# A change to a kernel

A Trainium2 kernel in raw Bass. Each change is traced through the code before it is run; then its result is given, and at the end why.

## The inputs

From the reference program:

~~~python
kernel_name = 'mk_xattn_ffn_d2_seqx_r4_dac6b2'
~~~

The reference program's inputs, by name, type and shape:

~~~text
x: float32 [16, 100, 256]
ctx_1024: float32 [16, 361, 256]
mask_BxS_ff1: float32 [16, 100]
mask_BxS2_ik0: int32 [16, 361]
L0_xattn_Wq: float32 [256, 1024]
L0_xattn_Wkv: float32 [256, 2048]
L0_xattn_Wout: float32 [1024, 256]
L0_xattn_bout: float32 [256]
L0_ffn_W_gate_router: float32 [256, 8]
L0_ffn_expert_bias: float32 [8]
L0_ffn_Wg: float32 [8, 256, 192]
L0_ffn_Wu: float32 [8, 256, 192]
L0_ffn_Wd: float32 [8, 192, 256]
L0_ffn_Wg_s: float32 [256, 192]
L0_ffn_Wu_s: float32 [256, 192]
L0_ffn_Wd_s: float32 [192, 256]
L1_xattn_Ws: float32 [256, 256]
L1_xattn_W: float32 [256, 256]
L1_xattn_w: float32 [256, 1]
L1_xattn_b: float32 [1, 256]
L1_xattn_Wcw: float32 [1, 256]
L1_xattn_bcw: float32 [1]
L1_xattn_Wcb: float32 [1, 256]
L1_xattn_bcb: float32 [1]
L1_ffn_w_gate: float32 [1024, 256]
L1_ffn_w_up: float32 [1024, 256]
L1_ffn_w_down: float32 [256, 1024]
~~~

## The kernel

This version passes the check below. Parts that the changes do not touch are left out, as marked.

~~~python
import concourse.bass as bass
from concourse import mybir
from contextlib import ExitStack
def kernel_body(
    nc, x_in, ctx_t, mask_in, wq_in, wkv_in, wout_in, bout_in, wr_in, ebias_in,
    wg_in, wu_in, wd_in, ws_in, w_in, wvec_in, b_in, wcw_in, bcw_in, wcb_in, bcb_in,
    fg_in, fu_in, fd_in, out,
):
    fp32 = mybir.dt.float32
    bf16 = mybir.dt.bfloat16
    f32r = mybir.dt.float32r
    i32 = mybir.dt.int32
# ... lines 13 to 15 left out
    ds = bass.ds
    B, S, D = x_in.shape
    C = ctx_t.shape[2]
    P = 128
    KD = D // P
# ... lines 21 to 24 left out
    NJ = (C + S - 1) // S
# ... lines 26 to 29 left out
    FT = F * (E + 1)
# ... lines 31 to 37 left out
    HALF = 4
    HALVES = 4
    UNIT = HALVES * HALF
    NU = (C + UNIT - 1) // UNIT
    CP = NU * UNIT
# ... lines 43 to 46 left out
    NP = B // 2
    NB = 4
    BC = (C + NB - 1) // NB
    CE = NB * BC
# ... lines 51 to 53 left out
    with ctx:
        def sb(name, shape, dt=fp32):
            return ctx.enter_context(nc.sbuf_tensor(name, shape, dt))
        def sem(name):
            return ctx.enter_context(nc.semaphore(name))
# ... lines 59 to 64 left out
        with ExitStack() as first:
            plain = {n: first.enter_context(nc.sbuf_tensor(n, [P, z], fp32)) for n, z in regions}
        rounded = {n: ctx.enter_context(nc.sbuf_tensor(n + "_r", [P, z], f32r)) for n, z in regions}
# ... lines 68 to 70 left out
        ctxb, ctx_lo = [m["ctxb"][:, :].rearrange("p (a k c) -> p a k c", a=2, k=KD) for m in (plain, rounded)]
        x = sb("x", [S, B, D])
        ident = sb("ident", [P, P])
        ident16 = sb("ident16", [P, P], bf16)
        ones = sb("ones", [P, P])
        headsel = sb("headsel", [P, 2, 4])
        simT = sb("simT", [P, C])
        half = sb("half", [S, B])
        stats = sb("stats", [S, B, 6])
# ... lines 80 to 85 stand in the diff
        ctx_hi = spare_r[:, 4096:4096 + 2 * KD * CE].rearrange("p (a k c) -> p a k c", a=2, k=KD)
        moe_hi = [spare_r[:, KD * FT * m:KD * FT * (m + 1)].rearrange("p (k n) -> p k n", k=KD) for m in range(2)]
        featT = spare[:, 0:3200].rearrange("p (k n) -> p k n", k=KD)
        xq = spare[:, 3200:4800].bitcast(bf16).rearrange("p (k n) -> p k n", k=KD)
        fq = spare[:, 4800:7872].bitcast(bf16).rearrange("p (m n) -> p m n", m=3)
        wq = att_w[:, 0:2048].rearrange("p (k n) -> p k n", k=KD)
        wkv = att_w[:, 2048:6144].rearrange("p (k n) -> p k n", k=KD)
        wq_lo = att_w_r[:, 0:2048].rearrange("p (k n) -> p k n", k=KD)
        wkv_lo = att_w_r[:, 2048:6144].rearrange("p (k n) -> p k n", k=KD)
# ... lines 95 to 100 left out
        moe_lo = [big_r[:, KD * FT * m:KD * FT * (m + 1)].rearrange("p (k n) -> p k n", k=KD) for m in range(2)]
# ... lines 102 to 111 left out
        wq_hi = work_r[:, 0:2048].rearrange("p (k n) -> p k n", k=KD)
# ... lines 113 to 136 left out
        wsx = sb("wsx", [P, KD, D])
# ... lines 138 to 143 left out
        wcrep = sb("wcrep", [P, 2, KD, S])
# ... lines 145 to 147 left out
        kflag = sb("kflag", [B, NU])
        kdown = sb("kdown", [B, NU])
        kdowni = sb("kdowni", [B, NU], i32)
        kcount = sb("kcount", [B, 2])
        rowf = sb("rowf", [1, 6, B])
        table = sb("table", [1, 3, B], i32)
        maskb = sb("maskb", [S, 2, C], i32)
        sm = sb("sm", [S, 10])
        fsc = sb("fsc", [P, 4, 3])
        amax = sb("amax", [S, 4, B])
        alpha = sb("alpha", [S, 2, B])
        hm = sb("hm", [S, 2, 4])
        xl = att_w[0:S, 0:B * D].rearrange("p (b d) -> p b d", b=B)
        psum = ctx.enter_context(nc.psum_tensor("psum", [P, 8, G], fp32))
        bank = [psum[:, i, :] for i in range(8)]
# ... lines 163 to 169 stand in the diff
            "a_chain e_in e_done w_in w_done x3_rdy "
            "fw_mean fw_bc fw_chain fw_rdy fg_mm fu_mm fs_done fh_chain hq_rdy hT_mm hT_ev fo_mm x4_rdy h_used "
            "c_in c_done ctx_x cnt_mm cnt_in d8 al_rdy").split():
            s[name] = sem(name)
        lns = [{k: sem(f"ln{n}_{k}") for k in ("stat", "rstd", "x", "T", "ev", "lo", "ch", "pch")} for n in range(4)]
        block = ctx.enter_context(nc.Block())
        def sum_of(b, par, u, hf):
            return (zt[hf], featT[:, :, ds(b * S, S)].unsqueeze(2).broadcast_to([P, KD, HALF, S]),
# ... lines 178 to 186 stand in the diff
            n = [0]
            def link(ins):
                n[0] += 1
                ins.then_inc(sm_, 1)
                eng.wait_ge(sm_, base + n[0])
            return link
        def f32(ap):
# ... lines 194 to 201 left out
        def ln_stats(dve, n, b):
            dve.bn_stats(row(stats, b), row(x, b)).then_inc(lns[n]["ch"], 1)
        def ln_vector(dve, n):
# ... lines 205 to 210 left out
            for b in range(B):
                dve.wait_ge(q["ch"], b + 1)
                dve.bn_aggr(meanvar[:, b, :], stats[:, b, :]).then_inc(q["stat"], 1)
            dve.wait_ge(q["stat"], B)
            dve.wait_ge(q["rstd"], 1)
            if n == 3:
                with dve.Fori(0, B) as b:
                    dve.tensor_scalar(row(xl, b), row(x, b),
                                      meanvar[:, ds(b, 1), 0:1].rearrange("p a s -> p (a s)"), rstd[:, ds(b, 1)],
                                      ALU.subtract, ALU.mult).then_inc(q["ch"], 1)
                dve.wait_ge(q["ch"], 2 * B)
                link = chain(dve, q["ch"], 2 * B)
# ... lines 223 to 225 left out
                link(dve.tensor_scalar(amax[:, 2, :], amax[:, 2, :], 127.0, None, ALU.mult))
                link(dve.tensor_scalar(amax[:, 1, :], amax[:, 1, :], 1.0 / 127.0, None, ALU.mult))
                with dve.Fori(0, NP) as i:
                    for par in range(2):
                        b = 2 * i + par
                        xb = row(xl, b)
                        base = 2 * B + 5 + 4 * i + 2 * par
                        dve.tensor_scalar(xb, xb, amax[:, 2, ds(b, 1)], 127.0, ALU.mult, ALU.min).then_inc(q["ch"], 1)
                        dve.wait_ge(q["ch"], base + 1)
                        dve.tensor_scalar(xb, xb, -128.0, ROUND, ALU.max, ALU.add).then_inc(q["ch"], 1)
                        dve.wait_ge(q["ch"], base + 2)
                        dve.wait_ge(q["T"], b + 1)
                        dve.tensor_scalar(lnN[:, par, :], xb, ROUND, None, ALU.subtract).then_inc(q["x"], 1)
            else:
                def normalise(b, par):
                    dve.wait_ge(q["T"], b + 1)
                    dve.tensor_scalar(lnN[:, par, :], row(x, b),
                                      meanvar[:, ds(b, 1), 0:1].rearrange("p a s -> p (a s)"), rstd[:, ds(b, 1)],
                                      ALU.subtract, ALU.mult).then_inc(q["x"], 1)
                def low_part(b, par):
# ... lines 246 to 248 left out
                    dve.tensor_tensor(lnT_lo[n][:, :, ds(b * S, S)],
                                      bank[6 + par][:, 0:KD * S].rearrange("p (k s) -> p k s", k=KD),
                                      f32(lnT_hi[:, :, ds(b * S, S)]), ALU.subtract).then_inc(q["lo"], 1)
                if n < 2:
                    dve.sem_inc(q["lo"], 2)
                normalise(0, 0)
                normalise(1, 1)
                with dve.Fori(0, NP - 1) as i:
# ... lines 257 to 261 left out
        def ln_gpsimd(pool, n):
            q = lns[n]
            pool.wait_ge(q["stat"], B)
            pool.tensor_scalar(vareps[:, :], meanvar[:, :, 1], EPS, None, ALU.add).then_inc(q["pch"], 1)
            pool.wait_ge(q["pch"], 1)
            pool.tensor_tensor(rstd[:, :], vareps[:, :], half[:, :], ALU.pow).then_inc(q["rstd"], 1)
        def ln_tensor(pe, n):
            q = lns[n]
            pe.sem_inc(q["T"], 2)
            with pe.Fori(0, NP) as i:
# ... lines 272 to 279 left out
        def ln_scalar(act, n):
            q = lns[n]
            dst = xq if n == 3 else lnT if n == 2 else lnT_hi
            act.sem_inc(q["ev"], 2)
            with act.Fori(0, NP) as i:
                for par in range(2):
                    b = 2 * i + par
                    act.wait_ge(q["T"], b + 3)
                    act.activation(dst[:, :, ds(b * S, S)],
                                   bank[6 + par][:, 0:KD * S].rearrange("p (k s) -> p k s", k=KD),
                                   ACT.Copy).then_inc(q["ev"], 1)
        def ln_done(eng, n):
            eng.wait_ge(lns[n]["lo" if n < 2 else "ev"], B + 2)
        @block.sync
        def _(sp):
# ... lines 295 to 298 left out
            def load_ctx(b, par, used, count):
                if used is not None:
                    sp.wait_ge(used, count)
                sp.dma_start(ctxb[:, par, :, PC:CE], ctx_t[ds(b, 1), :, :].rearrange("a (k p) c -> p (a k) c", p=P)
# ... lines 303 to 306 left out
            with sp.Fori(1, NP) as i:
                for par in range(2):
                    load_ctx(2 * i + par, par, s["k_mm"], HC // 2 * (2 * i + par - 1))
            sp.wait_ge(s["k_mm"], HC // 2 * B)
            load_ctx(0, 0, None, 0)
            load_ctx(1, 1, None, 0)
            sp.wait_ge(s["prod_rdy"], B * (HC // 2) + 2)
            sp.dma_start(wg, wg_in.rearrange("(k p) n -> p k n", p=P)).then_inc(s["ld_gu"], 16)
            sp.dma_start(wu, wu_in.rearrange("(k p) n -> p k n", p=P)).then_inc(s["ld_gu"], 16)
            with sp.Fori(1, NP) as i:
# ... lines 317 to 322 left out
            def load_mask(b, par):
                sp.dma_start(maskb[:, par, :], mask_in[ds(b, 1), :].broadcast_to([S, C])
# ... lines 325 to 332 left out
            with sp.Fori(1, NP) as i:
# ... lines 334 to 338 left out
            with sp.Fori(0, NP) as i:
                sp.wait_ge(s["x4_rdy"], 2 * i + 4)
                sp.dma_start(out[ds(2 * i, 2)].rearrange("b s d -> s b d"), x[:, ds(2 * i, 2), :]).then_inc(s["st_out"], 16)
            sp.wait_ge(s["st_out"], 16 * NP)
        @block.gpsimd
        def _(pool):
# ... lines 345 to 363 left out
            pool.memset(headsel[DH:P, 0, 1:2], 1.0).then_inc(s["const"], 1)
# ... lines 365 to 380 left out
            pool.wait_ge(s["const"], 1)
            for par in range(2):
                link(pool.memset(f32(ctx_lo[:, par, :, 0:PC]), 0.0))
                last = pool.memset(f32(ctx_hi[:, par, :, 0:PC]), 0.0)
                last.then_inc(s["pad_rdy"], 1)
            pool.wait_ge(s["pad_rdy"], 2)
            pool.wait_ge(s["wq_hi"], 1)
            pool.tensor_tensor(wq_lo, wq, f32(wq_hi), ALU.subtract).then_inc(s["wq_lo"], 1)
# ... lines 389 to 393 left out
            pool.wait_ge(s["wkv_hi"], 1)
            pool.tensor_tensor(wkv_lo[:, :, 0:INNER], wkv[:, :, 0:INNER], f32(wk_hi), ALU.subtract).then_inc(s["wkv_lo"], 1)
            pool.wait_ge(s["wkv_hi"], 2)
            def ctx_low(n, par):
                pool.wait_ge(s["ctx_hi"], n + 1)
                pool.tensor_tensor(ctx_lo[:, par, :, PC:CE], ctxb[:, par, :, PC:CE], f32(ctx_hi[:, par, :, PC:CE]),
                                   ALU.subtract).then_inc(s["ctx_lo"], 1)
            ctx_low(0, 0)
            pool.tensor_tensor(wkv_lo[:, :, INNER:], wkv[:, :, INNER:], f32(wv_hi), ALU.subtract).then_inc(s["wkv_lo"], 1)
# ... lines 403 to 408 left out
            pool.sem_inc(s["pv_done"], 2)
            def sum_keys(b, par):
                for j in range(1, NJ):
# ... lines 412 to 415 left out
                    pool.tensor_tensor(pacc[par][0:n, :], pacc[par][0:n, :], ptmp[(par * (NJ - 1) + j - 1) % 2][0:n, :],
                                       ALU.add).then_inc(s["pv_done"], 1)
# ... lines 418 to 424 left out
            for m, wgt in enumerate((wg, wu)):
                pool.wait_ge(s["moe_hi"], m + 1)
                pool.tensor_tensor(moe_lo[m], wgt, f32(moe_hi[m]), ALU.subtract).then_inc(s["moe_lo"], 1)
            ln_gpsimd(pool, 2)
            ln_gpsimd(pool, 3)
        @block.tensor
        def _(pe):
# ... lines 432 to 434 left out
            pe.wait_ge(s["wq_lo"], 1)
            with pe.Fori(0, NT) as t:
                for c in range(HC):
                    pe.wait_ge(s["q_ev"], t * HC + c + 1)
                    by_parts(pe, bank[c % 2][:, 0:N4],
                             [[w_[:, k, c * P:(c + 1) * P] for k in range(KD)] for w_ in (wq_hi, wq_lo)],
                             [[l_[:, k, ds(t * N4, N4)] for k in range(KD)] for l_ in (lnT_hi, lnT_lo[0])]
                             ).then_inc(s["q_ready"], 1)
# ... lines 443 to 446 left out
            pe.wait_ge(s["wkv_lo"], 1)
            pe.wait_ge(s["const"], 1)
            pe.wait_ge(s["q_ev"], NT * HC + 2)
            def sims(b, par, m, turn):
                pe.wait_ge(s["prod_rdy"], (HC // 2) * b + m + 3)
                if m == 0:
                    pe.wait_ge(s["st_ev"], b + 1)
# ... lines 454 to 458 left out
                last.then_inc(s["sim_mm"], 1)
                if m == 1 and turn:
                    turn_sims(b - 1)
            def turn_sims(b):
                pe.wait_ge(s["st_ev"], b + 3)
                pe.wait_ge(s["sim_ev"], b + 1)
                for j in range(NJ):
                    last = pe.transpose(bank[6][0:JR[j], j * P:(j + 1) * P], simT[:, j * S:j * S + JR[j]], ident[:, :])
                last.then_inc(s["sim_tp"], 1)
            pe.wait_ge(s["sim_zero"], 2)
            pe.sem_inc(s["sim_mm"], 2)
            def keys(b, par, m):
                if m == 0:
                    pe.wait_ge(s["ctx_lo"], b + 1)
                pe.wait_ge(s["prod_rdy"], (HC // 2) * b + m + 1)
                for u in range(2):
                    c = 2 * m + u
                    last = by_parts(pe, bank[2 * (m % 2) + u][:, 0:CE],
                                    [[w_[:, k, c * P:(c + 1) * P] for k in range(KD)] for w_ in (wk_hi, wkv_lo)],
                                    [[c_[:, par, k, :] for k in range(KD)] for c_ in (ctx_hi, ctx_lo)])
                last.then_inc(s["k_mm"], 1)
# ... lines 480 to 488 left out
            with pe.Fori(0, NP - 1) as i:
# ... lines 490 to 493 left out
            pe.wait_ge(s["sim_ev"], B + 1)
            def values(b, par):
                pe.wait_ge(s["ctx_lo"], B + b + 1)
                for j in range(NJ):
                    pe.wait_ge(s["v_used"], NJ * b + j + 1)
                    for n in range(2):
                        last = by_parts(pe, bank[2 * (j % 2) + n][0:JR[j], :],
                                        [[c_[:, par, k, PC + j * S:PC + j * S + JR[j]] for k in range(KD)] for c_ in (ctx_hi, ctx_lo)],
                                        [[wv_hi[:, k, n * G:(n + 1) * G] for k in range(KD)],
                                         [wkv_lo[:, k, INNER + n * G:INNER + (n + 1) * G] for k in range(KD)]])
                    last.then_inc(s["v_mm"], 1)
            def project(b, par):
                pe.wait_ge(s["pv_done"], (NJ - 1) * (b + 1) + 2)
                for c in range(HC):
                    if c % 4 == 0:
                        pe.wait_ge(s["tp_ev"], 2 * b + c // 4 + 1)
                    last = pe.transpose(bank[4 + c // 4][:, (c % 4) * S:(c % 4 + 1) * S],
                                        pacc[par][:, c * P:(c + 1) * P], ident[0:S, 0:S])
                    if c % 4 == 3:
                        last.then_inc(s["tp_done"], 1)
                pe.wait_ge(s["tp_ev"], 2 * b + 4)
                pe.wait_ge(s["x1_rdy"], b + 1)
                for c in range(HC):
                    last = pe.matmul(bank[6 + par][0:S, 0:D], oT[:, c, :], wout[:, c, :],
                                     start=(c == 0), stop=(c == HC - 1))
                last.then_inc(s["o_mm"], 1)
            pe.wait_ge(s["ld_wout"], 16)
            pe.sem_inc(s["tp_done"], 4)
            pe.sem_inc(s["o_mm"], 1)
            pe.wait_ge(s["wkv_lo"], 2)
            values(0, 0)
            with pe.Fori(0, NP - 1) as i:
                for par in range(2):
                    b = 2 * i + par
                    values(b + 1, 1 - par)
                    project(b, par)
            values(B - 1, 1)
            project(B - 2, 0)
            project(B - 1, 1)
# ... lines 533 to 541 left out
            pe.wait_ge(s["moe_lo"], 2)
            with pe.Fori(0, NT) as t:
                for c in range(FC):
                    w = min(P, FT - c * P)
                    before = pe.to_reg(t * FC + c + 1)
# ... lines 547 to 549 left out
                    for bk, hi, lo in ((0, moe_hi[0], moe_lo[0]), (2, moe_hi[1], moe_lo[1])):
                        last = by_parts(pe, bank[bk + c % 2][0:w, 0:N4],
                                        [[w_[:, k, c * P:c * P + w] for k in range(KD)] for w_ in (hi, lo)],
                                        [[l_[:, k, ds(t * N4, N4)] for k in range(KD)] for l_ in (lnT_hi, lnT_lo[1])])
# ... lines 554 to 566 left out
            ln_tensor(pe, 2)
            ln_done(pe, 2)
            with pe.Fori(0, NT) as t:
                for m in range(KD):
                    pe.wait_ge(s["f_ev"], t * KD + m + 1)
                    for k in range(KD):
                        last = pe.matmul(bank[m][:, 0:N4], wx[:, k, m * P:(m + 1) * P], lnT[:, k, ds(t * N4, N4)],
# ... lines 574 to 584 stand in the diff
                        for k in range(KD):
# ... lines 586 to 600 stand in the diff
                    pe.wait_ge(s["row_ev"], unit + 1)
                for k in range(KD):
                    n = 32 * (KD * (h % 2) + k)
                    last = pe.matmul(bank[4][n:n + 2, 0:HALF * S], wpair[:, k, 1 - h // 2:3 - h // 2],
                                     ht[h][:, k, :, :], start=(h < 2), stop=(h >= 2), skip_group_check=True)
                last.then_inc(s["rho_mm"], 1)
            def turn_logits(unit, u, par):
                pe.wait_ge(s["row_ev"], unit + 2)
                turned = bank[6 + par][0:S, 0:CP].rearrange("p (u h t) -> p u t h", h=HALVES, t=HALF)
                for t in range(HALF):
# ... lines 611 to 625 stand in the diff
            pe.wait_ge(s["rho_zero"], 1)
            pe.wait_ge(s["c_done"], 1)
# ... lines 628 to 644 stand in the diff
            pe.wait_ge(s["fw_rdy"], 9)
            pe.sem_inc(s["hT_mm"], 1)
            pe.sem_inc(s["fo_mm"], 1)
            def up(b):
                for hf in range(2):
                    for m, (bk, used) in enumerate(((0, "fs_done"), (2, "h_used"))):
                        pe.wait_ge(s[used], 2 * b + hf + 1)
                        for k in range(KD):
                            last = pe.matmul(bank[bk + hf][0:S, :], xq[:, k, ds(b * S, S)],
# ... lines 654 to 670 left out
            with pe.Fori(0, NP - 1) as i:
# ... lines 672 to 677 left out
        @block.scalar
        def _(act):
            act.wait_ge(s["const"], 1)
            act.activation(sm[:, 9:10], half[:, 0:1], ACT.Copy).then_inc(s["act_set"], 1)
            act.wait_ge(s["act_set"], 1)
            act.wait_ge(s["ld_wq"], 16)
            act.activation(wq_hi, wq, ACT.Copy).then_inc(s["wq_hi"], 1)
            ln_scalar(act, 0)
            act.sem_inc(s["q_ev"], 2)
            with act.Fori(0, NT) as t:
                for c in range(HC):
                    act.wait_ge(s["q_ready"], t * HC + c + 1)
                    act.activation(qT[:, c, ds(t * N4, N4)], bank[c % 2][:, 0:N4], ACT.Copy, scale=DH ** -0.5
                                   ).then_inc(s["q_ev"], 1)
            act.sem_inc(s["st_ev"], 2)
            def ctx_high(i, par):
                act.wait_ge(s[f"ld_ctx{par}"], 16 * i + 16)
                act.activation(ctx_hi[:, par, :, PC:CE], ctxb[:, par, :, PC:CE], ACT.Copy).then_inc(s["ctx_hi"], 1)
            def sims_rows(b, par):
                act.wait_ge(s["sim_mm"], (HC // 2) * (b + 1) + 2)
                act.wait_ge(s["sim_ev"], b + 1)
                act.activation(simT[:, :], bank[4 + par][:, 0:C], ACT.Copy).then_inc(s["st_ev"], 1)
            with act.Fori(0, NP - 1) as i:
# ... lines 701 to 705 left out
            ctx_high(NP, 0)
            ctx_high(NP, 1)
            act.wait_ge(s["max_sub"], 1)
            act.activation(sim[:, :, :, :], sim[:, :, :, :], ACT.Exp).then_inc(s["exp_done"], 1)
            act.sem_inc(s["tp_ev"], 2)
# ... lines 711 to 717 left out
            with act.Fori(0, NP - 1) as i:
                for par in range(2):
                    ctx_high(NP + i + 1, par)
# ... lines 721 to 724 left out
            for m, wgt in enumerate((wg, wu)):
                act.activation(moe_hi[m], wgt, ACT.Copy).then_inc(s["moe_hi"], 1)
# ... lines 727 to 731 left out
            act.activation(sm[:, 9:10], half[:, 0:1], ACT.Silu).then_inc(s["act_set"], 1)
            act.wait_ge(s["act_set"], 2)
            with act.Fori(0, NT) as t:
                for c in range(FC):
                    w = min(P, FT - c * P)
                    act.wait_ge(s["g_mm"], t * FC + c + 1)
                    act.wait_ge(s["h_rdy"], t * FC + c + 1)
# ... lines 739 to 744 stand in the diff
            act.sem_inc(s["t_done"], HALVES * (NU + 1))
            act.wait_ge(s["ld_misc"], 16 * 11)
            with act.Fori(0, NT) as t:
                for m in range(KD):
                    act.wait_ge(s["f_mm"], t * KD + m + 1)
                    act.activation(featT[:, m, ds(t * N4, N4)], bank[m][:, 0:N4], ACT.Identity, bias=bcol[:, m:m + 1]
                                   ).then_inc(s["f_ev"], 1)
            def copy_blocks(block, copy, done):
                with act.If_lt(act.to_reg(block), NB - 1):
                    with act.Fori(block, NB - 1) as j:
                        copy(j)
                copy(NB - 1).then_inc(s[done], 1)
            def copy_txt(b, par, block):
                this = act.to_reg(b + 1)
                act.wait_ge(s["tab_rdy"], 1)
                act.wait_ge(s["t_mm"], this)
                copy_blocks(block, lambda j: act.activation(txtT[par][:, :, ds(j * BC + PAD - PC, BC)],
                                                            psum[:, 0:KD, ds(j * BC, BC)], ACT.Copy), "t_ev")
            def copy_cw(b, par, block):
                this = act.to_reg(b + 1)
                act.wait_ge(s["tab_rdy"], 1)
                act.wait_ge(s["ctx_x"], this)
                copy_blocks(block, lambda j: act.activation(cwb[par][:, :, ds(j * BC, BC)],
                                                            psum[0:S, 2:4, ds(j * BC, BC)], ACT.Copy), "cw_ev")
            def copy_rows(unit):
                act.wait_ge(s["rho_mm"], HALVES * unit + 2 * HALVES)
                act.wait_ge(s["rho_tp"], unit + 1)
                act.activation(lrow, bank[4][:, 0:HALF * S], ACT.Copy).then_inc(s["row_ev"], 1)
            def tanhs(first, ends):
                with act.Fori(first, NU) as u:
                    for h in range(HALVES):
                        q = HALVES * (ends + u) + h
# ... lines 777 to 779 left out
                        if h == 0:
                            copy_rows(ends + u - 1)
            def exps(b):
                act.wait_ge(s["e_in"], b + 3)
                act.activation(ee[:, :], rho[:, 1, :], ACT.Exp, bias=sm[:, 0:1], accum_out=sm[:, 1:2]
                               ).then_inc(s["e_done"], 1)
            def weights(b):
                act.wait_ge(s["w_in"], b + 1)
                for m in range(2):
# ... lines 789 to 794 stand in the diff
                block = block_of(act, b)
                units = units_of(act, b)
                copy_txt(b, b, block)
                copy_cw(b, b, block)
                tanhs(*units)
            with act.Fori(0, NP - 1) as i:
                for par in range(2):
                    b = 2 * i + par
                    block = block_of(act, b + 2)
                    units = units_of(act, b + 2)
                    exps(b)
                    copy_txt(b + 2, par, block)
# ... lines 807 to 814 stand in the diff
                weights(b)
            ln_scalar(act, 3)
            act.wait_ge(s["al_rdy"], 2)
            act.sem_inc(s["fs_done"], 2)
            act.sem_inc(s["hT_ev"], 1)
            def gate(b, par):
                for hf in range(2):
                    this = act.to_reg(2 * b + hf + 1)
                    act.wait_ge(s["al_rdy"], 2)
                    act.wait_ge(s["fg_mm"], this)
                    act.wait_ge(s["h_used"], this)
                    act.activation(g2[par][:, hf * G:(hf + 1) * G], bank[hf][0:S, :], ACT.Silu,
                                   scale=alpha[:, 0, ds(b, 1)]).then_inc(s["fs_done"], 1)
# ... lines 828 to 833 left out
            with act.Fori(0, NP - 1) as i:
# ... lines 835 to 840 left out
        @block.vector
        def _(dve):
            ln_vector(dve, 0)
            link = chain(dve, s["tab_chain"])
            dve.wait_ge(s["ld_mrow"], 16)
            dve.wait_ge(s["const"], 1)
# ... lines 847 to 849 left out
            link(dve.tensor_tensor(kflag[:, :], kflag[:, :], kdown[:, :], ALU.mult))
            link(dve.tensor_reduce(kcount[:, 0:1], kflag[:, :], AX.X, ALU.max))
            link(dve.tensor_scalar(mnz[:, :], mrow[:, :], 0.0, None, ALU.is_gt))
            link(dve.tensor_reduce(kcount[:, 1:2], mnz[:, :], AX.X, ALU.max))
            dve.tensor_scalar(kcount[:, 0:1], kcount[:, 0:1], 1.0, None, ALU.max).then_inc(s["cnt_in"], 1)
            dve.tensor_copy(ident16[:, :], ident[:, :]).then_inc(s["d8"], 1)
            dve.tensor_copy(down8[:, :], down8i[:, :]).then_inc(s["d8"], 1)
# ... lines 857 to 863 stand in the diff
                link(dve.tensor_scalar(rowf[:, 4, :], rowf[:, 2, :], float(UNIT), float(j * BC + PAD - PC), ALU.mult, ALU.is_ge))
# ... lines 865 to 872 stand in the diff
            dve.memset(wpair[:, :, :], 0.0).then_inc(s["wp_rdy"], 1)
            dve.wait_ge(s["wp_rdy"], 1)
            dve.tensor_copy(wpair[:, :, 1], wvec[:, :]).then_inc(s["wp_rdy"], 1)
            dve.wait_ge(s["ld_wkv"], 16)
            dve.tensor_copy(wk_hi, wkv[:, :, 0:INNER]).then_inc(s["wkv_hi"], 1)
            for n in range(2):
                dve.wait_ge(s[f"ld_ctx{n}"], 16)
                dve.tensor_copy(ctx_hi[:, n, :, PC:CE], ctxb[:, n, :, PC:CE]).then_inc(s["ctx_hi"], 1)
            dve.tensor_copy(wv_hi, wkv[:, :, INNER:]).then_inc(s["wkv_hi"], 1)
            dve.memset(sim[:, :, NJ - 1, :], NEG).then_inc(s["s_chain"], 1)
            dve.wait_ge(s["s_chain"], 1)
            for n in (4, 5):
                dve.memset(bank[n][:, 0:C], 0.0).then_inc(s["sim_zero"], 1)
            dve.sem_inc(s["prod_rdy"], 2)
            dve.sem_inc(s["sim_ev"], 1)
            dve.wait_ge(s["q_ev"], NT * HC + 2)
            def products(b, m):
                g = (HC // 2) * b + m
                k2 = psum[:, 2 * (m % 2):2 * (m % 2) + 2, PC:CE]
                dve.wait_ge(s["k_mm"], g + 1)
                dve.wait_ge(s["sim_mm"], g + 1)
                q2 = qT[:, 2 * m:2 * m + 2, ds(b * S, S)]
                dve.tensor_tensor(prod[m % 2][:, :, 0:JF * S].rearrange("p u (j s) -> p u j s", s=S),
                                  k2[:, :, 0:JF * S].rearrange("p u (j s) -> p u j s", s=S),
                                  q2.unsqueeze(2).broadcast_to([P, 2, JF, S]), ALU.mult)
                dve.tensor_tensor(prod[m % 2][:, :, JF * S:C], k2[:, :, JF * S:C],
                                  qT[:, 2 * m:2 * m + 2, ds(b * S, C - JF * S)], ALU.mult).then_inc(s["prod_rdy"], 1)
            def copy_sims(b):
                dve.wait_ge(s["sim_tp"], b + 1)
                turned = bank[6].rearrange("p (j q r) -> p j q r", j=NJ, q=4)
                rows = row(sim.rearrange("p b j h -> p b (j h)"), b).rearrange("p (j h) -> p j h", j=NJ)
                for n, j0, j1 in ((S, 0, JF), (JR[-1], JF, NJ)):
                    for r in range(2):
                        last = dve.tensor_copy(rows[0:n, j0:j1, 8 * r:8 * r + 8].rearrange("p j (q h) -> p j q h", h=2),
                                               turned[0:n, j0:j1, :, 2 * r:2 * r + 2])
                last.then_inc(s["sim_ev"], 1)
            for m in range(HC // 2):
                products(0, m)
            with dve.Fori(1, B) as b:
# ... lines 912 to 915 left out
            link = chain(dve, s["s_chain"], 1)
            dve.wait_ge(s["sim_ev"], B + 1)
            link(dve.tensor_reduce(smax[:, :, :], sim[:, :, :, :].rearrange("p b j h -> p b h j"), AX.X, ALU.max))
            dve.tensor_tensor(sim[:, :, :, :], sim[:, :, :, :], smax[:, :, :].unsqueeze(2).broadcast_to([S, B, NJ, H]),
                              ALU.subtract).then_inc(s["max_sub"], 1)
            dve.wait_ge(s["exp_done"], 1)
            link(dve.tensor_reduce(ssum[:, :, :], sim[:, :, :, :].rearrange("p b j h -> p b h j"), AX.X, ALU.add))
            link(dve.reciprocal(ssum[:, :, :], ssum[:, :, :]))
            link(dve.tensor_tensor(sim[:, :, :, :], sim[:, :, :, :], ssum[:, :, :].unsqueeze(2).broadcast_to([S, B, NJ, H]),
                                   ALU.mult))
            dve.sem_inc(s["v_used"], 2)
            dve.sem_inc(s["x1_rdy"], 2)
            def weigh_v(b, par):
                for j in range(NJ):
# ... lines 930 to 937 left out
                    ins = dve.tensor_tensor(dst[0:n, :].rearrange("p (h d) -> p h d", h=H),
                                            psum[0:n, 2 * (j % 2):2 * (j % 2) + 2, :].rearrange("p w (h d) -> p (w h) d", d=DH),
                                            sim[0:n, ds(b, 1), j, :].rearrange("p a h -> p (a h)").unsqueeze(2).broadcast_to([n, H, DH]),
                                            ALU.mult)
                    ins.then_inc(s["v_used"], 1)
            def residual1(b, par):
                dve.wait_ge(s["o_mm"], b + 2)
                dve.tensor_tensor(row(x, b), bank[6 + par][0:S, 0:D], row(x, b), ALU.add).then_inc(s["x1_rdy"], 1)
# ... lines 946 to 949 left out
            with dve.Fori(0, NP - 1) as i:
# ... lines 951 to 958 left out
            link = chain(dve, s["r_chain"])
# ... lines 960 to 965 left out
            link(dve.tensor_tensor(biased, score, ebias[:, :].unsqueeze(1).broadcast_to([S, B, E]), ALU.add))
            for n, pick in enumerate((one, two)):
                link(dve.tensor_reduce(best, biased, AX.X, ALU.max))
                link(dve.tensor_tensor(hit, biased, each(best), ALU.is_equal))
                link(dve.tensor_tensor(hit, hit, down8[:, :].unsqueeze(1).broadcast_to([S, B, E]), ALU.mult))
                link(dve.tensor_reduce(order, hit, AX.X, ALU.max))
                link(dve.tensor_tensor(pick, hit, each(order), ALU.is_equal))
                if n == 0:
                    link(dve.scalar_tensor_tensor(biased, pick, NEG, biased, ALU.mult, ALU.add))
            link(dve.tensor_tensor(w, one, two, ALU.add))
            link(dve.tensor_tensor(w, w, score, ALU.mult))
            link(dve.tensor_reduce(total, w, AX.X, ALU.add))
            link(dve.tensor_scalar(total, total, 1e-20, None, ALU.add))
            link(dve.reciprocal(total, total))
            link(dve.tensor_tensor(gate_w[:, :, :], w, each(total), ALU.mult))
            dve.sem_inc(s["h_rdy"], 2)
            dve.sem_inc(s["d_used"], 4)
            with dve.Fori(0, NT) as t:
                for c in range(FC):
                    w_ = min(P, FT - c * P)
                    dve.wait_ge(s["silu_done"], t * FC + c + 1)
                    dve.tensor_tensor(hT[0:w_, c, :], sg[0:w_, c % 2, :], bank[2 + c % 2][0:w_, 0:N4], ALU.mult
                                      ).then_inc(s["h_rdy"], 1)
                for lb in range(TB):
                    b = t * TB + lb
                    for n, e in enumerate([E] + list(range(E))):
# ... lines 992 to 995 left out
                        if e == E:
                            ins = dve.tensor_tensor(row(x, b), pd, row(x, b), ALU.add)
                        else:
                            ins = dve.scalar_tensor_tensor(row(x, b), pd, gate_w[:, ds(b, 1), e], row(x, b),
                                                           ALU.mult, ALU.add)
# ... lines 1001 to 1005 left out
            for m in range(3):
                dve.tensor_reduce(fsc[:, 0, m:m + 1], fw[m], AX.X, ALU.add, apply_absolute_value=True).then_inc(s["fw_mean"], 1)
            ln_vector(dve, 2)
            link = chain(dve, s["fw_chain"])
            dve.wait_ge(s["fw_bc"], 1)
            link(dve.tensor_scalar(fsc[:, 1, :], bank[7][:, 0:3], 1.0 / (D * FI), 1e-5, ALU.mult, ALU.max))
            link(dve.reciprocal(fsc[:, 2, :], fsc[:, 1, :]))
            qlink = chain(dve, s["fw_rdy"])
            for m in range(3):
                qlink(dve.tensor_scalar(fw[m], fw[m], fsc[:, 2, m:m + 1], 1.0, ALU.mult, ALU.min))
                qlink(dve.tensor_scalar(fw[m], fw[m], -1.0, ROUND, ALU.max, ALU.add))
                qlink(dve.tensor_scalar(fq[:, m, :], fw[m], ROUND, None, ALU.subtract))
            dve.wait_ge(s["f_ev"], NT * KD + 2)
            for par in range(2):
# ... lines 1020 to 1027 stand in the diff
                this = dve.to_reg(b + 2)
                dve.wait_ge(s["tab_rdy"], 1)
                dve.wait_ge(s["t_ev"], this)
                with dve.Fori(first, NU) as u:
                    for h in range(HALVES):
# ... lines 1033 to 1046 stand in the diff
                                              ALU.mult, ALU.add))
# ... lines 1048 to 1054 stand in the diff
                                              scalar=0.0, op0=ALU.mult, op1=ALU.add, accum_out=sm[:, 2:3]))
# ... lines 1056 to 1094 stand in the diff
                dve.tensor_scalar(alpha[:, m, :], amax[:, 1, :], fsc[0:S, 1, m:m + 1], None, ALU.mult).then_inc(s["al_rdy"], 1)
            dve.wait_ge(s["al_rdy"], 2)
            dve.sem_inc(s["h_used"], 2)
            dve.sem_inc(s["x4_rdy"], 2)
            NH = 7
            def hidden(b, par):
                link = chain(dve, s["fh_chain"], NH * b)
                for hf in range(2):
                    dve.wait_ge(s["fu_mm"], 2 * b + hf + 1)
                    dve.wait_ge(s["fs_done"], 2 * b + hf + 3)
                    dve.scalar_tensor_tensor(h2[par][:, hf * G:(hf + 1) * G], bank[2 + hf][0:S, :], alpha[:, 1, ds(b, 1)],
                                             g2[par][:, hf * G:(hf + 1) * G], ALU.mult, ALU.mult).then_inc(s["h_used"], 1)
# ... lines 1107 to 1111 left out
                link(dve.tensor_scalar(m[:, 1:2], m[:, 1:2], 127.0, None, ALU.mult))
                link(dve.tensor_scalar(m[:, 2:3], m[:, 0:1], 1.0 / 127.0, fsc[0:S, 1, 2:3], ALU.mult, ALU.mult))
                link(dve.tensor_scalar(h2[par], h2[par], m[:, 1:2], 127.0, ALU.mult, ALU.min))
                link(dve.tensor_scalar(h2[par], h2[par], -128.0, ROUND, ALU.max, ALU.add))
                dve.wait_ge(s["hT_mm"], b + 1)
                dve.tensor_scalar(hq, h2[par], ROUND, None, ALU.subtract).then_inc(s["hq_rdy"], 1)
            def residual4(b, par):
                dve.wait_ge(s["fo_mm"], b + 2)
                dve.scalar_tensor_tensor(row(x, b), bank[6 + par][0:S, 0:D], hm[:, par, 2:3], row(x, b),
                                         ALU.mult, ALU.add).then_inc(s["x4_rdy"], 1)
            hidden(0, 0)
            with dve.Fori(0, NP - 1) as i:
# ... lines 1124 to 1162 left out
~~~

## The check

Each version is built for the chip and then run in the instruction-level simulator with its race detector on. The run must end, and the outputs must be finite and agree with the reference within bounds. A version can fail by a data race, a semaphore race, a deadlock, NaN or inf, wrong values, a read of memory that it has not written, or a refusal by the build. The simulator fills memory that was never written with NaN and refuses most reads of bytes that still belong to an earlier tile.

## Change 1, to the kernel above

~~~diff
--- before.py
+++ after.py
@@ -80,6 +80,7 @@
         meanvar = sb("meanvar", [S, B, 2])
         vareps = sb("vareps", [S, B])
         rstd = sb("rstd", [S, B])
+        shift = sb("shift", [S, B])
         lnN = sb("lnN", [S, 2, D])
         wk_hi = spare_r[:, 0:2048].rearrange("p (k n) -> p k n", k=KD)
         wv_hi = spare_r[:, 2048:4096].rearrange("p (k n) -> p k n", k=KD)
@@ -163,7 +164,7 @@
         s = {}
         for name in (
             "ld_x0 ld_x1 ld_x2 ld_x3 ld_misc ld_wq ld_wkv ld_wout ld_gu ld_moe ld_ff ld_ctx0 ld_ctx1 ld_mrow ld_mask0 ld_mask1 st_out ident_rdy "
-            "wq_hi wq_lo wkv_hi wkv_lo pad_rdy ctx_hi ctx_lo moe_hi moe_lo sim_zero act_set wp_rdy const p_chain q_ready q_ev qT_ev k_mm prod_rdy sim_mm sim_tp st_ev sim_ev s_chain max_sub exp_done p_rdy "
+            "wq_hi wq_lo wkv_hi wkv_lo pad_rdy ctx_hi ctx_lo moe_hi moe_lo ab_done sim_zero act_set wp_rdy const p_chain q_ready q_ev qT_ev k_mm prod_rdy sim_mm sim_tp st_ev sim_ev s_chain max_sub exp_done p_rdy "
             "v_mm v_used pv_done tp_done tp_ev o_mm x1_rdy bo_rdy "
             "r_mm sig_done r_chain gw_rdy g_mm silu_done h_rdy d_mm d_used x2_chain "
             "f_mm f_ev tab_chain tab_rdy t_mm t_ev cw_mm cw_ev rho_zero z_rdy t_done rho_mm rho_tp row_ev "
@@ -178,9 +179,9 @@
                     txtT[par][:, :, ds(u * UNIT + hf * HALF, HALF)].unsqueeze(3).broadcast_to([P, KD, HALF, S]))
         def units_of(eng, b):
             return (eng.value_load(table[0:1, 0, ds(b, 1)], min_val=0, max_val=NU - 1),
-                    eng.value_load(table[0:1, 1, ds(b, 1)], min_val=1, max_val=B * NU))
+                    eng.value_load(table[0:1, 2, ds(b, 1)], min_val=1, max_val=B * NU))
         def block_of(eng, b):
-            return eng.value_load(table[0:1, 2, ds(b, 1)], min_val=0, max_val=NB - 1)
+            return eng.value_load(table[0:1, 1, ds(b, 1)], min_val=0, max_val=NB - 1)
         def row(t, b):
             return t[:, ds(b, 1), :].rearrange("p a d -> p (a d)")
         def chain(eng, sm_, base=0):
@@ -574,11 +575,10 @@
                                          start=(k == 0), stop=(k == KD - 1))
                     last.then_inc(s["f_mm"], 1)
             pe.wait_ge(s["f_ev"], NT * KD + 2)
-            def project_ctx(b, par, i):
-                block = block_of(pe, b)
+            def project(b, par, i, block, outs, weights, free, done):
                 this = pe.to_reg(b + 1)
                 pe.wait_ge(s["tab_rdy"], 1)
-                pe.wait_ge(s["t_ev"], this)
+                pe.wait_ge(s[free], this)
                 pe.wait_ge(s[f"ld_ctx{par}"], 2 * 16 * (B // 2) + 16 * i + 16)
                 def columns(outs, weights, j):
                     for dst, w_ in zip(outs, weights):
@@ -586,15 +586,16 @@
                             last = pe.matmul(dst[:, ds(j * BC, BC)], w_(k), ctxb[:, par, k, ds(j * BC, BC)],
                                              start=(k == 0), stop=(k == KD - 1))
                     return last
-                for outs, weights, done in (
-                        ([bank[m] for m in range(KD)], [lambda k, m=m: wsx[:, k, m * P:(m + 1) * P] for m in range(KD)], "t_mm"),
-                        ([bank[2 + m][0:S, :] for m in range(2)], [lambda k, m=m: wcrep[:, m, k, :] for m in range(2)], "ctx_x")):
-                    if done == "ctx_x":
-                        pe.wait_ge(s["cw_ev"], this)
-                    with pe.If_lt(pe.to_reg(block), NB - 1):
-                        with pe.Fori(block, NB - 1) as j:
-                            columns(outs, weights, j)
-                    columns(outs, weights, NB - 1).then_inc(s[done], 1)
+                with pe.If_lt(pe.to_reg(block), NB - 1):
+                    with pe.Fori(block, NB - 1) as j:
+                        columns(outs, weights, j)
+                columns(outs, weights, NB - 1).then_inc(s[done], 1)
+            def project_txt(b, par, i, block):
+                project(b, par, i, block, [bank[m] for m in range(KD)],
+                        [lambda k, m=m: wsx[:, k, m * P:(m + 1) * P] for m in range(KD)], "t_ev", "t_mm")
+            def project_cw(b, par, i, block):
+                project(b, par, i, block, [bank[2 + m][0:S, :] for m in range(2)],
+                        [lambda k, m=m: wcrep[:, m, k, :] for m in range(2)], "cw_ev", "ctx_x")
             def logits(unit, h):
                 pe.wait_ge(s["t_done"], HALVES * unit + h + HALVES + 1)
                 if h == 0:
@@ -611,15 +612,22 @@
                     last = pe.matmul(turned[:, ds(u, 1), t, :].rearrange("p a h -> p (a h)"),
                                      lrow[:, t * S:(t + 1) * S], rowsel[:, :], start=True, stop=True)
                 last.then_inc(s["rho_tp"], 1)
-            def all_logits(b, par, first, ends):
+            def all_logits(b, par, between=None):
+                first, ends = units_of(pe, b)
                 this = pe.to_reg(b + 1)
                 pe.wait_ge(s["tab_rdy"], 1)
                 pe.wait_ge(s["e_in"], this)
-                with pe.Fori(first, NU) as u:
+                def one_unit(u):
                     for h in range(1, HALVES):
                         logits(ends + u, h)
                     turn_logits(ends + u, u, par)
                     logits(ends + u + 1, 0)
+                one_unit(first)
+                if between is not None:
+                    between()
+                with pe.If_lt(pe.to_reg(first), NU - 1):
+                    with pe.Fori(first + 1, NU) as u:
+                        one_unit(u)
             pe.wait_ge(s["fw_mean"], 3)
             pe.matmul(bank[7][:, 0:3], ones[:, :], fsc[:, 0, :], start=True, stop=True).then_inc(s["fw_bc"], 1)
             pe.wait_ge(s["tab_rdy"], 1)
@@ -628,17 +636,20 @@
             pe.wait_ge(s["wp_rdy"], 2)
             pe.sem_inc(s["rho_tp"], NU + 1)
             pe.sem_inc(s["rho_mm"], HALVES * (NU + 1))
-            project_ctx(0, 0, 0)
+            block = block_of(pe, 0)
+            project_txt(0, 0, 0, block)
+            project_cw(0, 0, 0, block)
             logits(NU, 0)
             with pe.Fori(0, NP - 1) as i:
                 for par in range(2):
                     b = 2 * i + par
-                    units = units_of(pe, b)
-                    project_ctx(b + 1, 1 - par, i + par)
-                    all_logits(b, par, *units)
-            project_ctx(B - 1, 1, NP - 1)
-            all_logits(B - 2, 0, *units_of(pe, B - 2))
-            all_logits(B - 1, 1, *units_of(pe, B - 1))
+                    block = block_of(pe, b + 1)
+                    project_txt(b + 1, 1 - par, i + par, block)
+                    all_logits(b, par, lambda: project_cw(b + 1, 1 - par, i + par, block))
+            block = block_of(pe, B - 1)
+            project_txt(B - 1, 1, NP - 1, block)
+            all_logits(B - 2, 0, lambda: project_cw(B - 1, 1, NP - 1, block))
+            all_logits(B - 1, 1)
             pe.wait_ge(s["x3_rdy"], B + 2)
             ln_tensor(pe, 3)
             ln_done(pe, 3)
@@ -739,6 +750,7 @@
                     act.activation(sg[0:w, c % 2, :], bank[c % 2][0:w, 0:N4], ACT.Silu).then_inc(s["silu_done"], 1)
             ln_scalar(act, 2)
             act.sem_inc(s["f_ev"], 2)
+            act.sem_inc(s["x3_rdy"], 2)
             act.sem_inc(s["t_ev"], 1)
             act.sem_inc(s["cw_ev"], 1)
             act.sem_inc(s["row_ev"], NU)
@@ -789,6 +801,16 @@
                     last = act.activation(sm[:, 5 + m:6 + m], sm[:, 2 + m:3 + m], ACT.Tanh,
                                           bias=bc[:, m:m + 1], scale=sm[:, 4:5])
                 last.then_inc(s["w_done"], 1)
+                ready = act.to_reg(b + 1)
+                act.wait_ge(s["tab_rdy"], 1)
+                act.wait_ge(s["w_done"], ready)
+                act.activation(sm[:, 7:8], rstd[:, ds(b, 1)], ACT.Identity, scale=sm[:, 5:6], bias=ones[0:S, 0:1])
+                act.activation(sm[:, 8:9], shift[:, ds(b, 1)], ACT.Identity, scale=sm[:, 5:6], bias=sm[:, 6:7]
+                               ).then_inc(s["ab_done"], 1)
+                act.wait_ge(s["tab_rdy"], 1)
+                act.wait_ge(s["ab_done"], ready)
+                act.activation(row(x, b), row(x, b), ACT.Identity, scale=sm[:, 7:8], bias=sm[:, 8:9]
+                               ).then_inc(s["x3_rdy"], 1)
             act.activation(sm[:, 9:10], half[:, 0:1], ACT.Exp).then_inc(s["act_set"], 1)
             act.wait_ge(s["rho_zero"], 1)
             for b in range(2):
@@ -807,8 +829,7 @@
                     weights(b)
                     copy_cw(b + 2, par, block)
                     tanhs(*units)
-            ends = act.value_load(table[0:1, 1, B - 1:B], min_val=1, max_val=B * NU)
-            copy_rows(ends + NU - 1)
+            copy_rows(units_of(act, B - 1)[1] + NU - 1)
             act.sem_inc(s["t_done"], 1)
             for b in (B - 2, B - 1):
                 exps(b)
@@ -857,7 +878,6 @@
             dve.wait_ge(s["cnt_mm"], 1)
             link(dve.tensor_copy(rowf[:, 0, :], bank[5][0:1, 0:B]))
             link(dve.tensor_copy(rowf[:, 3, :], bank[5][0:1, B:2 * B]))
-            link(dve.tensor_tensor_scan(rowf[:, 1, :], ones[0:1, 0:B], rowf[:, 0, :], 0.0, ALU.mult, ALU.add))
             link(dve.tensor_scalar(rowf[:, 2, :], rowf[:, 0, :], -1.0, float(NU), ALU.mult, ALU.add))
             link(dve.tensor_copy(table[:, 0, :], rowf[:, 2, :]))
             for j in range(1, NB):
@@ -865,8 +885,9 @@
                 link(dve.tensor_tensor(rowf[:, 4, :], rowf[:, 4, :], rowf[:, 3, :], ALU.mult))
                 link(dve.tensor_copy(rowf[:, 5, :], rowf[:, 4, :]) if j == 1 else
                      dve.tensor_tensor(rowf[:, 5, :], rowf[:, 4, :], rowf[:, 5, :], ALU.add))
-            link(dve.tensor_copy(table[:, 2, :], rowf[:, 5, :]))
-            dve.tensor_copy(table[:, 1, :], rowf[:, 1, :]).then_inc(s["tab_rdy"], 1)
+            link(dve.tensor_copy(table[:, 1, :], rowf[:, 5, :]))
+            link(dve.tensor_tensor_scan(rowf[:, 1, :], ones[0:1, 0:B], rowf[:, 0, :], 0.0, ALU.mult, ALU.add))
+            dve.tensor_copy(table[:, 2, :], rowf[:, 1, :]).then_inc(s["tab_rdy"], 1)
             dve.wait_ge(s["ld_misc"], 16 * 11)
             dve.tensor_copy(wcrep[:, :, :, :], wc[:, :, :].unsqueeze(3).broadcast_to([P, 2, KD, S])
                             ).then_inc(s["c_done"], 1)
@@ -1020,8 +1041,8 @@
                 link(dve.memset(txtT[par][:, :, 0:PAD], 0.0))
                 link(dve.memset(cwb[par], 0.0))
                 link(dve.memset(bank[6 + par][:, 0:CP], 0.0))
+            link(dve.scalar_tensor_tensor(shift[:, :], meanvar[:, :, 0], -1.0, rstd[:, :], ALU.mult, ALU.mult))
             dve.memset(bank[4][:, 0:HALF * S], 0.0).then_inc(s["rho_zero"], 1)
-            dve.sem_inc(s["x3_rdy"], 2)
             dve.sem_inc(s["e_in"], 2)
             dve.sem_inc(s["z_rdy"], HALVES * (NU + 1))
             def sums(b, par, first, ends):
@@ -1033,14 +1054,13 @@
                         q = HALVES * (ends + u) + h
                         dve.wait_ge(s["t_done"], q + 1)
                         dve.tensor_tensor(*sum_of(b, par, u, h), ALU.add).then_inc(s["z_rdy"], 1)
-            NS = 6
+            NS = 4
             def mask_logits(b, par, i, ahead=None):
+                turned = dve.to_reg(units_of(dve, b)[1] + NU + 1)
+                units = None if ahead is None else units_of(dve, ahead)
                 link = chain(dve, s["a_chain"], NS * b)
                 dve.wait_ge(s[f"ld_mask{par}"], 16 * i + 16)
                 link(dve.tensor_scalar(rho[:, 0, :], maskb[:, par, :], -1.0, 1.0, ALU.mult, ALU.add))
-                ends = dve.value_load(table[0:1, 1, ds(b, 1)], min_val=1, max_val=B * NU)
-                turned = dve.to_reg(ends + NU + 1)
-                units = None if ahead is None else units_of(dve, ahead)
                 dve.wait_ge(s["tab_rdy"], 1)
                 dve.wait_ge(s["rho_tp"], turned)
                 link(dve.scalar_tensor_tensor(rho[:, 1, :], rho[:, 0, :], NEG, bank[6 + par][0:S, PAD:CP],
@@ -1048,7 +1068,7 @@
                 dve.tensor_reduce(sm[:, 0:1], rho[:, 1, :], AX.X, ALU.max, negate=True).then_inc(s["e_in"], 1)
                 return units
             def sum_ctx(b, par):
-                link = chain(dve, s["a_chain"], NS * b + 4)
+                link = chain(dve, s["a_chain"], NS * b + 2)
                 dve.wait_ge(s["e_done"], b + 1)
                 dve.wait_ge(s["cw_ev"], b + 2)
                 link(dve.tensor_tensor_reduce(out=rho[:, 2, :], in0=ee[:, :], in1=cwb[par][:, 0, PC:CE], scale=1.0,
@@ -1056,39 +1076,30 @@
                 link(dve.tensor_tensor_reduce(out=rho[:, 2, :], in0=ee[:, :], in1=cwb[par][:, 1, PC:CE], scale=1.0,
                                               scalar=0.0, op0=ALU.mult, op1=ALU.add, accum_out=sm[:, 3:4]))
                 dve.reciprocal(sm[:, 4:5], sm[:, 1:2]).then_inc(s["w_in"], 1)
-            def residual3(b):
-                mean, a, a1, c = meanvar[:, ds(b, 1), 0], sm[:, 4:5], sm[:, 7:8], sm[:, 8:9]
-                link = chain(dve, s["a_chain"], NS * b + 2 + NS)
-                dve.wait_ge(s["w_done"], b + 1)
-                dve.tensor_scalar(a1, sm[:, 5:6], rstd[:, ds(b, 1)], 1.0, ALU.mult, ALU.add)
-                link(dve.tensor_scalar(a, sm[:, 5:6], rstd[:, ds(b, 1)], None, ALU.mult))
-                link(dve.scalar_tensor_tensor(c, mean, a, sm[:, 6:7], ALU.mult, ALU.subtract))
-                dve.tensor_scalar(row(x, b), row(x, b), a1, c, ALU.mult, ALU.subtract).then_inc(s["x3_rdy"], 1)
+            def last_stats(b):
                 dve.wait_ge(s["x3_rdy"], b + 3)
                 ln_stats(dve, 3, b)
             sums(0, 0, *units_of(dve, 0))
             sums(1, 1, *units_of(dve, 1))
             units = mask_logits(0, 0, 0, 2)
-            dve.sem_inc(s["a_chain"], 2)
             sum_ctx(0, 0)
             sums(2, 0, *units)
             with dve.Fori(0, NP - 2) as i:
                 for d in (1, 2):
                     b = 2 * i + d
                     units = mask_logits(b, d % 2, i + d // 2, b + 2)
-                    residual3(b - 1)
+                    last_stats(b - 1)
                     sum_ctx(b, d % 2)
                     sums(b + 2, d % 2, *units)
             units = mask_logits(B - 3, 1, NP - 2, B - 1)
-            residual3(B - 4)
+            last_stats(B - 4)
             sum_ctx(B - 3, 1)
             sums(B - 1, 1, *units)
             for b in (B - 2, B - 1):
                 mask_logits(b, b % 2, NP - 1)
-                residual3(b - 1)
+                last_stats(b - 1)
                 sum_ctx(b, b % 2)
-            dve.sem_inc(s["a_chain"], 2)
-            residual3(B - 1)
+            last_stats(B - 1)
             dve.wait_ge(s["x3_rdy"], B + 2)
             ln_vector(dve, 3)
             for m in range(2):
~~~

### Trace

1. The hunks, in order.
- New SBUF tensor `shift` [S, B]; new semaphore `ab_done`.
- `units_of` reads `table` row 2 and `block_of` reads row 1.
- PE: `project_ctx` splits into `project_txt` (banks 0..KD-1, `t_ev`, `t_mm`) and `project_cw` (banks 2, 3, `cw_ev`, `ctx_x`). `block_of` moves out.
- PE: `all_logits` loads its own units, peels the first unit and calls `between` after it. The call order changes.
- ACT: `sem_inc(x3_rdy, 2)` is added. `weights` gains three activations on `sm[:,7:9]` and `row(x,b)`. The last `copy_rows` uses `units_of`.
- DVE: the scan moves later; `table` rows 1 and 2 swap.
- DVE: writes `shift`; the `x3_rdy` seed is removed; NS goes from 6 to 4; the loads in `mask_logits` move up; `residual3` becomes `last_stats`; two `a_chain` increments are removed.

2. Sizes. `wq` holds 2048 = KD·INNER columns. HC is at least 8, from `2 * b + c // 4` and the wait 2b+4, so INNER = 1024 and KD = 2. Banks 0-1 (txt) and 2-3 (cw) are disjoint.

3. Table rows. Row 0 is NU − count, row 1 the block (`rowf[:,5]`), row 2 the scan of `rowf[:,0]`. `units_of` reads rows 0 and 2, and `block_of` reads row 1, so they agree. The scan is linked before the copy that raises `tab_rdy`. On PE the first `block_of(pe, 0)` follows `pe.wait_ge(s["tab_rdy"], 1)`. The DVE loads in `mask_logits` come after earlier `units_of(dve, 0)` calls. `dve.wait_ge(s["wp_rdy"], 1)`, which waits for a DVE memset issued after the table copies, first orders those behind the table.

4. `a_chain` count. `mask_logits(b)` links twice from 4b and `sum_ctx(b)` links twice from 4b+2. For b=0 the values are 1, 2, then 3, 4; for b=1 they are 5, 6, then 7, 8. The last batch ends at 4B. `last_stats` has no link, so every base is met exactly.

5. `x3_rdy`. The seed of 2 comes from ACT, and `weights(b)` adds one on the same engine, giving b+3. `last_stats(b)` waits for b+3 and PE for B+2. `ab_done` reaches b+1 after `weights(b)`, equal to `ready`.

6. Arithmetic. The old form was x·(t5·rstd+1) − (mean·t5·rstd − t6). The new form has sm7 = rstd·t5 + 1, sm8 = (−mean·rstd)·t5 + t6, and x·sm7 + sm8. They are equal. Scale and bias are [S,1] fp32 SBUF pointers, which ScalarE accepts.

7. First read of `shift`. DVE writes it through `link` before the memset that raises `rho_zero`, and ACT passes `act.wait_ge(s["rho_zero"], 1)` before any `weights`. `rstd` and `meanvar` of LN 2 were waited for in `ln_vector(dve, 2)`. For n=3, `ln_gpsimd` rewrites `rstd` after `stat` reaches B. That follows `ln_stats(dve, 3, b)`, each behind `x3_rdy` ≥ b+3, so ACT's reads are finished.

8. Same-engine order on ACT. `sm[:,5:7]` is read after `w_done` ≥ b+1. That increment sits on the second Tanh only. `sm[:,7:9]` is read after `ab_done`, which also sits on the second write only. The Trainium skill, "PSUM — Partial Sum Buffer", gives ScalarE's queue as strict FIFO, and an increment attached to an instruction fires on its completion. The reuse across batches runs as follows: the x activation of b raises `x3_rdy` b+3, DVE `last_stats(b)` waits for it before `sum_ctx(b+1)` raises `w_in`, and `weights(b+1)` waits for `w_in` ≥ b+2. So `sm[:,5:9]` is rewritten only after its readers finish.

9. Lost wait. `residual3` carried `dve.wait_ge(s["w_done"], b + 1)`, which guarded `sm[:,2:5]` against the next `sum_ctx`. `x3_rdy` ≥ b+3 lies behind ACT's own `w_done` wait, and `last_stats(b-1)` precedes `sum_ctx(b)` in every place, so the guard survives. `row(x,b)` was last written by DVE long before `w_in`, and the next reader waits on `x3_rdy`.

10. Can the later `project_cw` close a cycle? ACT's order is txt(0), cw(0), tanhs(0), txt(1), cw(1), tanhs(1), then per b: exps(b), txt(b+2), weights(b), cw(b+2), tanhs(b+2). PE's order is txt(0), cw(0), logits(NU,0), txt(1), then `all_logits(0)`: one_unit(first), cw(1), the remaining units.

11. Unit numbers. Let n0 be the count of batch 0, at least 1. Then first = NU − n0 and ends = n0, so the first unit is NU and the last NU+n0−1. `t_done` is seeded with 4(NU+1). `logits(unit,h)` waits for 4·unit+h+5. `logits(NU,0)` needs 4NU+5, one tanh past the seed. `tanhs(0)` issues 4·n0 tanhs, so `t_done` reaches 4NU+4+4n0. The increment line itself is left out, but the seed, these waits and the closing `act.sem_inc(s["t_done"], 1)` imply one per h.

12. Case n0 ≥ 2. one_unit(first) ends with `logits(NU+1, 0)`, needing 4NU+9 ≤ 4NU+4+4n0. It is met within `tanhs(0)`. `project_cw(1)` waits for `cw_ev` ≥ 2, given by cw(0), and raises `ctx_x` to 2. The last unit then needs the first tanh of batch 1. ACT reaches it through `copy_txt(1)` (`t_mm` 2, done) and `copy_cw(1)` (`ctx_x` 2, done). No cycle arises.

13. Case n0 = 1. one_unit(first) is also the last unit. Its `logits(NU+1, 0)` needs 4NU+9, while `tanhs(0)` stops at 4NU+8. The ninth is the first tanh of batch 1. ACT issues it only after `copy_cw(1)`, which waits for `ctx_x` ≥ 2. That increment belongs to `project_cw(1)`, called by `between()` after one_unit returns. PE waits on ACT and ACT waits on PE. In the old order cw(b+1) came before all of `all_logits(b)`.

14. Middle and last trips. In `all_logits(b)` the trailing `logits(…+1, 0)` of the last unit needs the first tanh of b+1, behind `copy_cw(b+1)` and `ctx_x` ≥ b+2. With one unit in batch b this hangs for any b from 0 to B−2. For b = B−1 `between` is None and `sem_inc(t_done, 1)` supplies the count. The delayed cw is otherwise safe: it waits for `cw_ev` ≥ b+2, raised by `copy_cw(b)`, which precedes `tanhs(b)`.

15. Does a one-unit batch occur? The count is the max of `kflag·kdown`, clamped by `ALU.max` with 1.0. A unit spans 16 columns. A batch whose mask is all zero gives 1, and the code treats that case on purpose, through `mnz` and `kcount[:, 1:2]`. A batch whose valid keys all lie in the last unit also gives 1. The mask's construction is left out, so the occurrence is not shown. `featT` gives B·S = 1600, so there are many batches, which raises the odds.

16. Context slot reuse. `project_cw(b+1)` now reads `ctxb` later. The lines of the load loop that wait before refilling it are left out. A semaphore named `ctx_x` is raised by the last reader, which would close it.

17. Weighing. Counts, arithmetic and new operands hold; the riskiest new access, ACT reading `shift`, is closed by `rho_zero`. The one fault found is the PE-ACT cycle of steps 13-14. It is certain on every schedule once any batch before the last has a single unit, and absent otherwise. The forecast is a deadlock, with a pass as the alternative if every batch spans two or more units.

Verdict before the run: it deadlocks (chance of passing: 42 in 100).

### Result

The version deadlocked.

~~~text
DeadlockException: Deadlock detected!
simulate(): machine quiescent with 7 timeline(s) still parked — deadlock:
  Core 0: ACT waits for PE, PE waits for ACT.
  The program has branches, so an instruction said to be still to come may never run.
  Core 0: ACT is stuck at I-4099 (CompareAndBranch, just after kernel.py:812): ctx_x (Sem200) is 9 and must be >= 10. PE I-2131 (Matmult, kernel.py:586) adds 1 on each pass of its loop, and PE is stuck in that loop at I-6893; 2 more instructions would add to it.
  Core 0: PE is stuck at I-6893 (FusedRegOps, just before kernel.py:612): row_ev (Sem177) is 54 and must be >= 55. ACT I-3976 (Activation, kernel.py:784) adds 1 on each pass of its loop, and ACT is stuck in that loop at I-4099; 2 more instructions would add to it.
  Core 0: SP is stuck at I-6840 (FusedRegOps, just before kernel.py:325): e_in (Sem179) is 10 and must be >= 11. DVE I-6042 (TensorReduce, kernel.py:1068) adds 1 on each pass of its loop, and DVE is stuck in that loop at I-7183; 4 more instructions would add to it.
  Core 0: PL is stuck at I-395 (TensorScalarPtr, kernel.py:266): ln3_stat (Sem229) is 0 and must be >= 16. DVE I-6491 (BNStatsAggregate, kernel.py:214) would add 1, but comes 148 instructions after I-7183, where DVE is stuck; 15 more instructions would add to it.
  Core 0: DVE is stuck at I-7183 (FusedRegOps, just before kernel.py:1056): t_done (Sem174) is 220 and must be >= 221. ACT I-3967 (Activation, kernel.py:791) adds 1 on each pass of its loop, and ACT is stuck in that loop at I-4099; 8 more instructions would add to it.
~~~

## Trying a fix

Step 13's cycle, at b = 8: ACT needs `ctx_x` 10 from `project_cw(9)`. PE stops earlier than step 13 says: `turn_logits(53)` wants `row_ev` 55, raised by `copy_rows(53)` in `tanhs(9)`. `between` must precede `turn_logits`; placing it after logits 1 to 3 keeps the delay.

~~~diff
--- before.py
+++ after.py
@@ -618,12 +618,12 @@
                 pe.wait_ge(s["tab_rdy"], 1)
                 pe.wait_ge(s["e_in"], this)
-                def one_unit(u):
+                def one_unit(u, between=None):
                     for h in range(1, HALVES):
                         logits(ends + u, h)
+                    if between is not None:
+                        between()
                     turn_logits(ends + u, u, par)
                     logits(ends + u + 1, 0)
-                one_unit(first)
-                if between is not None:
-                    between()
+                one_unit(first, between)
                 with pe.If_lt(pe.to_reg(first), NU - 1):
                     with pe.Fori(first + 1, NU) as u:
~~~

Logits 1 to 3 need only `tanhs(b)`, and `project_cw(b+1)` needs `cw_ev` from `copy_cw(b)`, which precedes those tanhs. ACT can then pass `copy_cw(b+1)`, run the first tanh of b+1 and raise `row_ev`. Banks 2 and 3 are disjoint from bank 4, and no count changes. The remaining risks are the left-out context refill waits and a race or value fault in batches the first run never reached; both look small. Chance of passing: 85 in 100.

The patched version passed the check.

The run confirms that every batch now gets through, the batches after 8 included, with no race or wrong value in the simulator; the patched version was not run on a chip. The patch cures the cycle and adds no wait. It issues `project_cw` before the first unit's `turn_logits` and following `logits` instead of after them, and keeps the rest of the change. The forecast's context refill risk rested on left-out lines.

## Why change 1 failed

The deciding rule comes from the code: the rows of a batch's last unit, except in the final batch, are copied by the next batch's `tanhs`, after `copy_cw`. In the passing kernel `project_ctx(b + 1, ...)` ran before all of `all_logits`, which kept this safe. Change 1 put `project_cw(b + 1)` after the `turn_logits` of the first unit of batch b. Where that unit is also the last, in a batch before the final one, the waits cannot be met on any schedule. The Trainium skill, "Debugging Trainium Hangs", lists unsatisfiable waits as a cause, so a chip would hang too (not run).

The trace in hindsight. The cycle was right, but the wait named is not the one that hangs. Steps 13 and 14 decided it. Step 13 blocks PE at "`logits(NU+1, 0)` needs 4NU+9". The count is right, but PE never gets there, because `turn_logits` comes first. Step 14 carries the same wait to the other batches. No step traced `row_ev`.

The result settles step 15: batch 8 has one unit. Step 11 inferred the left-out `t_done` increment, and the message's 220 = 4·53+3+5 agrees. Step 16 rested on left-out lines and on a guess from a name. The patched version keeps that arrangement and passes.

To carry over. When a producer is moved later into a loop whose trip count comes from the data, run the smallest count by hand and list, in program order, every wait that now precedes it, here `row_ev` as well as `t_done`. Follow each wait to its increment on the other engine and see whether that increment sits behind the moved producer.
